# A change to a kernel

A Trainium2 kernel in Tile for eight cores. Each change is traced through the code before it is run; then its result is given, and at the end why.

## The inputs

From the reference program:

~~~python
kernel_name = 'mk_seq_preln_d1_jaxref_r8_f2b9a6'
_drawn_inputs = setup_float32
def setup_float32(seed: int=0):
    np.random.seed(seed)
    _w = jnp.asarray
    def _L0_attn_setup():
        import jax, jax.numpy as jnp
        import numpy as np
        D_MODEL = 256
        N_HEADS = 16
        N_KV = 4
        GROUP = N_HEADS // N_KV
        D_K = D_MODEL // N_HEADS
        D_V = D_MODEL // N_KV
        THETA = 10000.0
        Q_DIM = N_HEADS * D_K
        K_DIM = N_KV * D_K
        V_DIM = N_KV * D_V
        def _apply_rope(t, sin, cos):
            half = t.shape[-1] // 2
            x1, x2 = (t[..., :half], t[..., half:])
            rot = jnp.concatenate([-x2, x1], axis=-1)
            return t * cos + rot * sin
        key = jax.random.key(0)
        k1, k2, k3 = jax.random.split(key, 3)
        x = jax.random.normal(k1, (2, 256, D_MODEL), dtype=jnp.float32)
        W_attn = jax.random.normal(k2, (D_MODEL, Q_DIM + K_DIM + V_DIM), dtype=jnp.float32) * 0.02
        W_out = jax.random.normal(k3, (N_HEADS * D_V, D_MODEL), dtype=jnp.float32) * 0.02
        b_out = jnp.zeros((D_MODEL,), dtype=jnp.float32)
        return {'x': x, 'W_attn': W_attn, 'W_out': W_out, 'b_out': b_out}
    _L0_attn_in = _L0_attn_setup()
    def _L0_ffn_setup():
        import jax, jax.numpy as jnp
        import numpy as np
        EPS = 1e-08
        def _quantize(w):
            gamma = jnp.mean(jnp.abs(w))
            return jnp.clip(jnp.round(w / (gamma + EPS)), -1.0, 1.0)
        def _bitlinear(x, w):
            return jnp.matmul(x, _quantize(w).T)
        key = jax.random.key(0)
        k1, k2, k3, k4 = jax.random.split(key, 4)
        d, h = (256, 704)
        x = jax.random.normal(k1, (4, 256, d), dtype=jnp.float32)
        w1 = jax.random.normal(k2, (h, d), dtype=jnp.float32)
        w2 = jax.random.normal(k3, (h, d), dtype=jnp.float32)
        w3 = jax.random.normal(k4, (d, h), dtype=jnp.float32)
        return {'x': x, 'w1': w1, 'w2': w2, 'w3': w3}
    _L0_ffn_in = _L0_ffn_setup()
    _d = {'L0_attn_x': _L0_attn_in['x'], 'L0_attn_W_attn': _L0_attn_in['W_attn'], 'L0_attn_W_out': _L0_attn_in['W_out'], 'L0_attn_b_out': _L0_attn_in['b_out'], 'L0_ffn_w1': _L0_ffn_in['w1'], 'L0_ffn_w2': _L0_ffn_in['w2'], 'L0_ffn_w3': _L0_ffn_in['w3']}
    _x0 = _d['L0_attn_x']
    _d['L0_attn_x'] = jax.random.normal(jax.random.fold_in(jax.random.key(0), 1), (1, 2048, 256), dtype=_x0.dtype)
    del _x0
    return _d
def setup_float32(seed=0):
    import zlib
    import numpy as np
    out = dict(_drawn_inputs(seed))
    spreads = {'L0_attn_b_out': (0.0, 0.304)}
    factors = {'L0_attn_W_attn': 6.77, 'L0_attn_W_out': 7.555}
    for name, (base, spread) in spreads.items():
        noise = np.random.default_rng([zlib.crc32(name.encode()), seed]).standard_normal(out[name].shape)
        drawn = base * np.exp(spread * noise) if base else spread * noise
        out[name] = jnp.asarray(drawn.astype(out[name].dtype))
    for name, factor in factors.items():
        out[name] = (out[name] * factor).astype(out[name].dtype)
    return out
def setup_inputs():
    return {k: jnp.asarray(v).astype(jnp.bfloat16) for k, v in setup_float32(0).items()}
~~~

## The kernel

This version passes the check below. Lines that stand in the diff are not repeated here, as marked.

~~~python
# ... lines 1 to 3 stand in the diff
F32 = mybir.dt.float32
BF16 = mybir.dt.bfloat16
F16 = mybir.dt.float16
ALU = mybir.AluOpType
ACTF = mybir.ActivationFunctionType
ENG = mybir.EngineType
D = 256
NH = 16
NG = 4
L = 2048
HID = 704
# ... lines 15 to 21 stand in the diff
        "L0_ffn_w1": (CORES, None),
        "L0_ffn_w2": (CORES, None),
        "L0_ffn_w3": (CORES, None),
    }
def _rope_table():
    inv = 1.0 / 10000.0 ** (np.arange(0, 16, 2, dtype=np.float32) / np.float32(16))
    fr = np.arange(L, dtype=np.float32)[:, None] * inv[None, :].astype(np.float32)
    s, c = np.sin(fr), np.cos(fr)
    return np.concatenate([c, c, -s, s], axis=1).astype(np.float32)
def _ap(view, offset, dims):
    return bass.AP(view.tensor, view.offset + offset, [list(view.ap[0])] + [list(d) for d in dims])
def kernel(tc, ins, outs):
    nc = tc.nc
    out = outs[0]
    x_d = ins["L0_attn_x"][0]
# ... lines 37 to 60 stand in the diff
        w2s = cp.tile([88, D], BF16, name="w2s")
        w3s = cp.tile([32, HID], BF16, name="w3s")
        xb = cp.tile([128, 2, D], F32, name="xb")
        nhalf = cp.tile([128, 1], F32, name="nhalf")
        onesf = cp.tile([128, 128], F32, name="onesf")
        send = [cp.tile([128, 384], BF16, name=f"send{t}") for t in range(2)]
# ... lines 67 to 119 stand in the diff
                rs = wk.tile([128, 1], F32, name="rs")
                nc.vector.bn_stats(out=st[:], in_=src)
                nc.vector.bn_aggr(out=mv[:], in_=st[:])
# ... lines 123 to 150 stand in the diff
                    nc.tensor.matmul(pqq, xT[:, k], wq, start=k == 0, stop=False, skip_group_check=True)
                    nc.tensor.matmul(
                        pq[:, 256:320], xT[:, k], wa[:, k, 256:320], start=False, stop=k == 1, skip_group_check=True
# ... lines 154 to 195 stand in the diff
            def compact():
                for i in range(1, 8):
                    for t in range(2):
                        src = recv[t][:, bass.ds(slots[i], 1)].rearrange("p r f -> p (r f)")
                        nc.vector.tensor_copy(out=kc[t][:, i], in_=src[:, 0:128].bitcast(F16))
# ... lines 201 to 212 stand in the diff
                        o = n * 176 + k * 88
                        nc.tensor.transpose(p[:, o : o + 88], w[:, k * 128 : (k + 1) * 128], ident[0:88, 0:88])
                for b in range(HB):
                    m = min(128, HID - b * 128)
                    o = 352 + b * 32
                    nc.tensor.transpose(p[0:m, o : o + 32], w3s[:, b * 128 : b * 128 + m], ident[0:32, 0:32])
                nc.vector.tensor_copy(out=wsend[:, 0:512], in_=p[:, 0:512])
                nc.vector.tensor_copy(out=wsend[0:64, 512:544], in_=p[0:64, 512:544])
                bcast(wrecv, wsend, 2)
            def weights_quant():
                tot = wk.tile([128, 3], F32, name="tot")
                nc.vector.tensor_reduce(
                    out=tot[:],
                    in_=wrecv[:, :, 544:550].bitcast(F32).rearrange("p r c -> p c r"),
# ... lines 227 to 234 stand in the diff
                nc.vector.tensor_scalar(out=th[:], in0=pg[:, 0:3], scalar1=0.5 * inv, scalar2=0.5e-8, op0=ALU.mult, op1=ALU.add)
                nc.vector.tensor_scalar(out=nth[:], in0=th[:], scalar1=-1.0, scalar2=None, op0=ALU.mult)
                def quant(dst, src, n):
                    shape = [128] + list(src.shape[1:])
                    neg = wk.tile([128, 8, 88], BF16, name="neg")
                    sz = int(np.prod(shape[1:]))
                    nv = neg[:].rearrange("p a b -> p (a b)")[:, 0:sz].rearrange("p (a b) -> p a b", b=shape[2])
                    nc.vector.tensor_scalar(out=nv, in0=src, scalar1=nth[:, n : n + 1], scalar2=None, op0=ALU.is_lt)
                    nc.vector.scalar_tensor_tensor(
                        out=dst, in0=src, scalar=th[:, n : n + 1], in1=nv, op0=ALU.is_gt, op1=ALU.subtract
                    )
                for n, dst in enumerate((w1q, w2q)):
# ... lines 247 to 336 stand in the diff
                for k in range(2):
                    nc.tensor.transpose(py[:, k], yn[:, k * 128 : (k + 1) * 128], identh[:])
# ... lines 339 to 359 stand in the diff
                        nc.scalar.activation(out=th[0:m, lo:hi], in_=pf[0:m, lo:hi], func=ACTF.Tanh, scale=0.5)
                        nc.vector.scalar_tensor_tensor(
                            out=hid[0:m, 2 * pr + lo : 2 * pr + hi],
                            in0=th[0:m, lo:hi],
                            scalar=1.0,
                            in1=pf[0:m, 2 + lo : 2 + hi],
                            op0=ALU.add,
# ... lines 367 to 424 stand in the diff
~~~

## The check

Each version is built for the chip and then run in the instruction-level simulator with its race detector on. The run must end, and the outputs must be finite and agree with the reference within bounds. A version can fail by a data race, a semaphore race, a deadlock, NaN or inf, wrong values, a read of memory that it has not written, or a refusal by the build. The simulator fills memory that was never written with NaN and refuses most reads of bytes that still belong to an earlier tile. Tile gives a tile its slot at its first write; tiles of one tag take their slots in the order in which the code first writes them, while other ready work may be reordered; a deadlock over slots is found when the kernel is built.

## Change 1, to the kernel above

~~~diff
--- before.py
+++ after.py
@@ -1,3 +1,4 @@
+from collections import deque
 import numpy as np
 import concourse.bass as bass
 from concourse import mybir
@@ -15,7 +16,6 @@
 NCORE = 8
 CORES = ("core_a", "core_b", "hbm")
 HB = 6
-BANKS = ((0, 6), (6, 12), (12, 16))
 def input_shard_spec():
     return {
         "L0_attn_x": (None, CORES, None),
@@ -37,24 +37,23 @@
     wa_d, wo_d, bo_d = ins["L0_attn_W_attn"], ins["L0_attn_W_out"], ins["L0_attn_b_out"]
     w1_d, w2_d, w3_d = ins["L0_ffn_w1"], ins["L0_ffn_w2"], ins["L0_ffn_w3"]
     rope_d = nc.inline_tensor(_rope_table(), name="rope_tab")
-    id_d = nc.inline_tensor(np.eye(128, dtype=np.float32), name="ident_tab")
+    id_d = nc.inline_tensor(np.eye(128, dtype=np.float16), name="ident_tab")
     pid_s = nc.sync.partition_id()
     pid_v = nc.vector.partition_id()
     slots = [None] + [nc.vector.snap((pid_v + i) % 8) for i in range(1, 8)]
     with (
         tc.sbuf_pool(name="const", bufs=1) as cp,
-        tc.sbuf_pool(name="pt", bufs=5) as ptp,
+        tc.sbuf_pool(name="pt", bufs=4) as ptp,
         tc.sbuf_pool(name="wk", bufs=2) as wk,
         tc.psum_pool(name="psS", bufs=2) as psS,
         tc.psum_pool(name="psA", bufs=1) as psA,
     ):
-        x_sb = cp.tile([128, 2, D], BF16, name="x_sb")
+        x_sb = [cp.tile([128, D], BF16, name=f"x_sb{t}") for t in range(2)]
         wa = cp.tile([128, 2, 576], BF16, name="wa")
         rope = cp.tile([128, 2, 32], F32, name="rope")
         ident = cp.tile([128, 128], BF16, name="ident")
         identh = cp.tile([128, 128], F16, name="identh")
         zero = cp.tile([128, 512], BF16, name="zero")
-        identf = cp.tile([128, 128], F32, name="identf")
         wo = cp.tile([128, 8, D], BF16, name="wo")
         bo = cp.tile([128, D], BF16, name="bo")
         w1s = cp.tile([88, D], BF16, name="w1s")
@@ -67,53 +66,56 @@
         recv = [cp.tile([128, 8, 384], BF16, name=f"recv{t}") for t in range(2)]
         kc = [cp.tile([128, 8, 128], F16, name=f"kc{t}") for t in range(2)]
         vc = [cp.tile([128, 8, 4, 65], BF16, name=f"vc{t}") for t in range(2)]
-        qz = [cp.tile([128, 4, 512], F16, name=f"qz{t}") for t in range(2)]
+        qz = [[cp.tile([128, 512], F16, name=f"qz{t}{g}") for g in range(4)] for t in range(2)]
+        own_p = {}
         wsend = cp.tile([128, 552], BF16, name="wsend")
         wrecv = cp.tile([128, 8, 552], BF16, name="wrecv")
         w1q = cp.tile([128, 2, HID], BF16, name="w1q")
         w2q = cp.tile([128, 2, HID], BF16, name="w2q")
         w3q = cp.tile([128, HB, D], BF16, name="w3q")
+        cT = [cp.tile([128, 8, 128], BF16, name=f"cT{t}") for t in range(2)]
         res = [cp.tile([128, D], BF16, name=f"res{t}") for t in range(2)]
         resr = [cp.tile([128, 8, D], BF16, name=f"resr{t}") for t in range(2)]
-        nc.sync.dma_start(out=x_sb[:], in_=x_d.rearrange("(t p) d -> p t d", p=128))
+        nc.sync.dma_start(out=x_sb[0][:], in_=x_d[0:128, :])
         nc.scalar.dma_start(out=wa[:], in_=wa_d[:, :].rearrange("(k p) n -> p k n", p=128))
-        nc.sync.dma_start(out=identf[:], in_=id_d[:, :])
+        nc.sync.dma_start(out=x_sb[1][:], in_=x_d[128:256, :])
+        nc.scalar.dma_start(out=identh[:], in_=id_d[:, :])
         nc.sync.dma_start(
             out=rope[:],
             in_=rope_d[:, :].rearrange("(r t p) c -> p r t c", p=128, t=2)[:, bass.ds(pid_s, 1)].rearrange("p r t c -> p (r t) c"),
         )
-        nc.scalar.dma_start(out=w1s[:], in_=w1_d[:, :])
+        nc.sync.dma_start(out=w1s[:], in_=w1_d[:, :])
         nc.sync.dma_start(out=w2s[:], in_=w2_d[:, :])
         nc.sync.dma_start(out=w3s[:], in_=w3_d[:, :])
         nc.sync.dma_start(out=bo[:], in_=bo_d[:].unsqueeze(0).to_broadcast([128, D]))
         nc.sync.dma_start(out=wo[:], in_=wo_d[:, :].rearrange("(b p) n -> p b n", p=128))
         rot = [[cp.tile([128, 640], F16, name=f"rot{t}{n}") for n in range(2)] for t in range(2)]
-        for t in range(2):
-            for n in range(2):
-                nc.gpsimd.memset(rot[t][n][:], 0.0)
-        nc.vector.memset(zero[:], 0.0)
-        for t in range(2):
-            nc.gpsimd.memset(qz[t][:].bitcast(F32), 0.0)
-        nc.vector.memset(nhalf[:], -0.5)
-        nc.vector.memset(onesf[:], 1.0)
-        nc.scalar.activation(out=wk.tile([128, 1], F32, name="warm")[:], in_=nhalf[:], func=ACTF.Exp)
-        for t in range(2):
-            nc.vector.memset(vc[t][:, :, :, 64:65], 1.0)
-        nc.vector.memset(wsend[:], 0.0)
-        nc.vector.tensor_copy(out=identh[:], in_=identf[:])
-        nc.vector.tensor_copy(out=ident[:], in_=identf[:])
+        for n in range(2):
+            nc.gpsimd.memset(rot[0][n][:].bitcast(F32), 0.0)
+        for g in range(4):
+            nc.gpsimd.memset(qz[0][g][:].bitcast(F32), 0.0)
         cc_ctx = tc.collective(
             replica_groups=[list(range(8))],
             shared_outs=[recv[0][:], recv[1][:], wrecv[:], resr[0][:], resr[1][:]],
             sems=5,
         )
-        with cc_ctx as cc, tc.manual_schedule(engines={ENG.PE, ENG.Activation}):
+        with cc_ctx as cc, tc.manual_schedule(engines={ENG.PE, ENG.Activation, ENG.DVE}):
+            nc.vector.memset(zero[:], 0.0)
+            nc.vector.memset(nhalf[:], -0.5)
+            nc.scalar.activation(out=wk.tile([128, 1], F32, name="warm")[:], in_=nhalf[:], func=ACTF.Exp)
+            nc.vector.memset(onesf[:], 1.0)
+            for t in range(2):
+                nc.vector.memset(vc[t][:, :, :, 64:65], 1.0)
             def bcast(dst, src, k):
                 inc = cc.remote_dma_broadcast_einops(
                     dst[:].bitcast(mybir.dt.uint16), src[:].bitcast(mybir.dt.uint16), remote_sem=cc.sems[k], repeat="R p f -> S p R f"
                 )
                 cc.wait_inc(cc.sems[k], inc, acquire=[dst[:]])
-            def layernorm_stats(src, nm):
+            def warm_pe(n):
+                w = psS.tile([128, 2, 512], F32, name="S")
+                for _ in range(n):
+                    nc.tensor.matmul(w[:, 0], zero[:, 0:128], zero[:], start=True, stop=True, skip_group_check=True)
+            def layernorm_stats(src):
                 st = wk.tile([128, 6], F32, name="st")
                 mv = wk.tile([128, 2], F32, name="mv")
                 ve = wk.tile([128, 1], F32, name="ve")
@@ -123,28 +125,23 @@
                 nc.vector.tensor_scalar(out=ve[:], in0=mv[:, 1:2], scalar1=1e-5, scalar2=None, op0=ALU.add)
                 nc.gpsimd.tensor_tensor(out=rs[:], in0=ve[:], in1=nhalf[:], op=ALU.pow)
                 return mv, rs
-            ln = []
-            xcs = []
-            for t in range(2):
-                mv, rs = layernorm_stats(x_sb[:, t], f"ln{t}")
+            rs_x = {}
+            def front_ln(t):
+                mv, rs_x[t] = layernorm_stats(x_sb[t][:])
                 xc = wk.tile([128, D], F16, name="xc")
-                nc.vector.tensor_scalar(out=xc[:], in0=x_sb[:, t], scalar1=mv[:, 0:1], scalar2=None, op0=ALU.subtract)
-                ln.append(rs)
-                xcs.append(xc)
-            def front_T(t):
-                p = psA.tile([128, 2, 128], F16, name="xT", tag="acc2" if t == 0 else "m")
+                nc.vector.tensor_scalar(out=xc[:], in0=x_sb[t][:], scalar1=mv[:, 0:1], scalar2=None, op0=ALU.subtract)
+                p = psA.tile([128, 2, 128], F16, name="xT", tag=("m", "po")[t])
                 for k in range(2):
-                    nc.tensor.transpose(p[:, k], xcs[t][:, k * 128 : (k + 1) * 128], identh[:])
+                    nc.tensor.transpose(p[:, k], xc[:, k * 128 : (k + 1) * 128], identh[:])
                 xT = wk.tile([128, 2, 128], F16, name="xTs")
-                nc.vector.tensor_copy(out=xT[:], in_=p[:])
-                return xT
+                return p, xT
             def front_qkv(t, xT):
                 if t == 0:
                     big = psS.tile([128, 2, 512], F32, name="S")
                     pq, pv = big[:, 0], big[:, 1]
                 else:
-                    pq = psA.tile([128, 512], F32, name="acc0")[:]
-                    pv = psA.tile([128, 512], F32, name="acc1")[:]
+                    pq = psA.tile([128, 512], F32, name="pq", tag="acc0")[:]
+                    pv = psA.tile([128, 512], F32, name="pv", tag="acc1")[:]
                 for k in range(2):
                     wq = wa[:, k, 0:256].rearrange("p (g j d) -> p j g d", g=4, j=4)
                     pqq = pq[:, 0:256].rearrange("p (j g d) -> p j g d", g=4, j=4)
@@ -154,42 +151,46 @@
                     )
                 for k in range(2):
                     nc.tensor.matmul(pv[:, 0:256], xT[:, k], wa[:, k, 320:576], start=k == 0, stop=k == 1)
-                rs = ln[t]
-                t1, t2 = rot[t]
-                qv = pq[:, 0:320].rearrange("p (h c) -> p h c", c=16)
-                t1v = t1[:].rearrange("p (h c) -> p h c", c=32)[:, :, 0:16]
-                t2v = t2[:].rearrange("p (h c) -> p h c", c=32)[:, :, 0:16]
-                cosb = rope[:, t, 0:16].unsqueeze(1).to_broadcast([128, 20, 16])
-                s0 = rope[:, t, 16:24].unsqueeze(1).to_broadcast([128, 20, 8])
-                s1 = rope[:, t, 24:32].unsqueeze(1).to_broadcast([128, 20, 8])
-                nc.vector.scalar_tensor_tensor(out=t1v, in0=qv, scalar=rs[:], in1=cosb, op0=ALU.mult, op1=ALU.mult)
-                nc.vector.scalar_tensor_tensor(out=t2v[:, :, 0:8], in0=qv[:, :, 8:16], scalar=rs[:], in1=s0, op0=ALU.mult, op1=ALU.mult)
-                nc.vector.scalar_tensor_tensor(out=t2v[:, :, 8:16], in0=qv[:, :, 0:8], scalar=rs[:], in1=s1, op0=ALU.mult, op1=ALU.mult)
-                if t == 0:
-                    nc.scalar.activation(out=send[t][:, 128:384], in_=pv[:, 0:256], func=ACTF.Copy, scale=rs[:])
-                else:
-                    nc.vector.tensor_scalar(out=send[t][:, 128:384], in0=pv[:, 0:256], scalar1=rs[:], scalar2=None, op0=ALU.mult)
-                return t1, t2
-            def front_rot(t, t1, t2):
-                if t == 0:
-                    big = psS.tile([128, 2, 512], F32, name="S")
-                    pq, pk = big[:, 0], big[:, 1, 0:128]
-                else:
-                    pq = psA.tile([128, 512], F32, name="acc2")[:]
-                    pk = psA.tile([128, 512], F32, name="m")[:, 0:128]
-                for n, tt in enumerate((t1, t2)):
-                    lk = tt[:, 512:640]
-                    nc.tensor.matmul(pk, lk, identh[:], start=n == 0, stop=n == 1)
-                nc.vector.tensor_copy(out=send[t][:, 0:128].bitcast(F16), in_=pk)
-                bcast(recv[t], send[t], t)
+                return pq, pv
+            def rope_part(t, pq, lo, hi):
+                n = hi - lo
+                rs = rs_x[t]
+                qv = pq[:, 16 * lo : 16 * hi].rearrange("p (h c) -> p h c", c=16)
+                t1v = rot[t][0][:, 32 * lo : 32 * hi].rearrange("p (h c) -> p h c", c=32)
+                t2v = rot[t][1][:, 32 * lo : 32 * hi].rearrange("p (h c) -> p h c", c=32)
+                cosb = rope[:, t, 0:16].unsqueeze(1).to_broadcast([128, n, 16])
+                s0 = rope[:, t, 16:24].unsqueeze(1).to_broadcast([128, n, 8])
+                s1 = rope[:, t, 24:32].unsqueeze(1).to_broadcast([128, n, 8])
+                nc.vector.scalar_tensor_tensor(
+                    out=t1v[:, :, 0:16], in0=qv, scalar=rs[:], in1=cosb, op0=ALU.mult, op1=ALU.mult
+                )
+                nc.vector.scalar_tensor_tensor(
+                    out=t2v[:, :, 0:8], in0=qv[:, :, 8:16], scalar=rs[:], in1=s0, op0=ALU.mult, op1=ALU.mult
+                )
+                nc.vector.scalar_tensor_tensor(
+                    out=t2v[:, :, 8:16], in0=qv[:, :, 0:8], scalar=rs[:], in1=s1, op0=ALU.mult, op1=ALU.mult
+                )
+            def rot_k(t):
+                pk = psA.tile([128, 512], F32, name="pk", tag="po")[:, 0:128]
+                for n in range(2):
+                    nc.tensor.matmul(pk, rot[t][n][:, 512:640], identh[:], start=n == 0, stop=n == 1)
+                return pk
+            def rot_q(t):
+                pqt = psA.tile([128, 512], F32, name="pqt", tag="m")[:]
                 for j in range(4):
-                    for n, tt in enumerate((t1, t2)):
-                        lq = tt[:, 128 * j : 128 * j + 128]
-                        nc.tensor.matmul(pq[:, j * 128 : (j + 1) * 128], lq, identh[:], start=n == 0, stop=n == 1)
-                for g in range(4):
-                    pr = slice(32 * g, 32 * g + 32)
-                    eng = nc.scalar.copy if (t == 0 and g % 2 == 0) else nc.vector.tensor_copy
-                    eng(out=qz[t][pr, g], in_=pq[pr, :])
+                    for n in range(2):
+                        nc.tensor.matmul(
+                            pqt[:, j * 128 : (j + 1) * 128],
+                            rot[t][n][:, 128 * j : 128 * j + 128],
+                            identh[:],
+                            start=n == 0,
+                            stop=n == 1,
+                        )
+                return pqt
+            def put_q(t, g, pqt, eng):
+                pr = slice(32 * g, 32 * g + 32)
+                eng(out=qz[t][g][pr, :], in_=pqt[pr, :])
+            def own_v(t):
                 nc.vector.tensor_copy(
                     out=vc[t][:, 0, :, 0:64], in_=send[t][:, 128:384].rearrange("p (g e) -> p g e", e=64)
                 )
@@ -201,12 +202,14 @@
                         nc.vector.tensor_copy(
                             out=vc[t][:, i, :, 0:64], in_=src[:, 128:384].rearrange("p (g e) -> p g e", e=64)
                         )
-            def weights_send():
+            def weights_sums():
+                nc.gpsimd.memset(wsend[:].bitcast(F32), 0.0)
                 sums = wsend[:, 544:550].bitcast(F32)
                 for n, (w, np_) in enumerate(((w1s, 88), (w2s, 88), (w3s, 32))):
                     nc.vector.tensor_reduce(
                         out=sums[0:np_, n : n + 1], in_=w[:], axis=mybir.AxisListType.X, op=ALU.add, apply_absolute_value=True
                     )
+            def weights_send():
                 p = psA.tile([128, 544], BF16, name="wT", tag="m")
                 for n, w in enumerate((w1s, w2s)):
                     for k in range(2):
@@ -227,8 +230,10 @@
                     axis=mybir.AxisListType.X,
                     op=ALU.add,
                 )
-                pg = psA.tile([128, 512], F32, name="m")
+                yield
+                pg = psA.tile([128, 512], F32, name="pg", tag="m")
                 nc.tensor.matmul(pg[:, 0:3], onesf[:], tot[:], start=True, stop=True)
+                yield
                 th = wk.tile([128, 3], F32, name="th")
                 nth = wk.tile([128, 3], F32, name="nth")
                 inv = 1.0 / float(HID * D)
@@ -247,90 +252,111 @@
                     for k in range(2):
                         o = n * 176 + k * 88
                         quant(dst[:, k].rearrange("p (r i) -> p r i", i=88), wrecv[:, :, o : o + 88], n)
+                        yield
                 for b in range(HB):
                     o = 352 + b * 32
                     quant(w3q[:, b].rearrange("p (r i) -> p r i", i=32), wrecv[:, :, o : o + 32], 2)
+                    if b % 2:
+                        yield
                 for t in range(2):
-                    nc.gpsimd.tensor_tensor(out=xb[:, t], in0=x_sb[:, t], in1=bo[:], op=ALU.add)
+                    nc.gpsimd.tensor_tensor(out=xb[:, t], in0=x_sb[t][:], in1=bo[:], op=ALU.add)
             def emit_S(item):
-                ph, t, i, half = item
                 s = psS.tile([128, 2, 512], F32, name="S")
-                for gg in range(2):
-                    g = 2 * half + gg
-                    k = send[t][:, 0:128].bitcast(F16) if i == 0 else kc[t][:, i]
-                    nc.tensor.matmul(s[:, gg], k, qz[ph][:, g], start=True, stop=True)
+                if item[0] == "own":
+                    _, ph, t, half = item
+                    for gg in range(2):
+                        nc.tensor.matmul(
+                            s[:, gg], send[t][:, 0:128].bitcast(F16), qz[ph][2 * half + gg][:], start=True, stop=True
+                        )
+                else:
+                    _, ph, g, i = item
+                    for t in range(2):
+                        nc.tensor.matmul(s[:, t], kc[t][:, i], qz[ph][g][:], start=True, stop=True)
                 return s
             def emit_exp(item, s):
-                ph, t, i, half = item
-                if ph == 1 and i == 0:
-                    p = cp.tile([128, 1024], BF16, name=f"pB{t}{half}")
+                if item[0] == "own":
+                    p = cp.tile([128, 1024], BF16, name="own_p%d%d%d" % item[1:])
+                    own_p[item[1:]] = p
                 else:
                     p = ptp.tile([128, 1024], BF16, name="P")
                 nc.scalar.activation(out=p[:], in_=s[:].rearrange("p a b -> p (a b)"), func=ACTF.Exp, scale=0.25)
                 return p
             accs = {}
-            def get_acc(ph):
-                if ph not in accs:
-                    accs[ph] = [psA.tile([128, 512], F32, name=f"acc{b}") for b in range(3)]
-                return accs[ph]
-            def emit_PV(item, p):
-                ph, t, i, half = item
-                acc = get_acc(ph)
-                for hh in range(8):
-                    h = 8 * half + hh
-                    b = next(n for n, (lo, hi) in enumerate(BANKS) if lo <= h < hi)
-                    o = (h - BANKS[b][0]) * 65
-                    first = t == 0 and i == 0
-                    last = t == 1 and i == 7
+            def pv4(ph, g, p, off, t, i, last=False):
+                first = (ph, g) not in accs
+                if first:
+                    accs[ph, g] = psA.tile([128, 512], F32, name="acc", tag=f"acc{g % 2}")
+                for j in range(4):
                     nc.tensor.matmul(
-                        acc[b][:, o : o + 65],
-                        p[:, hh * 128 : (hh + 1) * 128],
-                        vc[t][:, i, h // 4, :],
-                        start=first and h == BANKS[b][0],
+                        accs[ph, g][:, j * 65 : j * 65 + 65],
+                        p[:, off + j * 128 : off + (j + 1) * 128],
+                        vc[t][:, i, g, :],
+                        start=first and j == 0,
                         stop=last,
                         skip_group_check=True,
                     )
-            def epilogue(ph):
-                tail = ph == 1
-                acc = get_acc(ph)
-                ctx = wk.tile([128, NH, 64], BF16, name="ctx")
-                rl = wk.tile([128, NH], F32, name="rl")
-                for b, (lo, hi) in enumerate(BANKS):
-                    n = hi - lo
-                    av = acc[b][:, 0 : n * 65].rearrange("p (h e) -> p h e", e=65)
-                    nc.vector.reciprocal(out=rl[:, lo:hi].unsqueeze(2), in_=av[:, :, 64:65])
-                    nc.vector.tensor_tensor(
-                        out=ctx[:, lo:hi],
-                        in0=av[:, :, 0:64],
-                        in1=rl[:, lo:hi].unsqueeze(2).to_broadcast([128, n, 64]),
-                        op=ALU.mult,
+            def pv_own(ph, g):
+                for t in range(2):
+                    pv4(ph, g, own_p[ph, t, g // 2], (g % 2) * 512, t, 0)
+            def pv_item(item, p):
+                _, ph, g, i = item
+                for t in range(2):
+                    pv4(ph, g, p, t * 512, t, i, last=i == 7)
+            po_t = {}
+            def group_ep(ph, g, tail=False):
+                av = accs[ph, g][:, 0:260].rearrange("p (h e) -> p h e", e=65)
+                rl = wk.tile([128, 4], F32, name="rl")
+                nc.vector.reciprocal(out=rl[:].unsqueeze(2), in_=av[:, :, 64:65])
+                ctx = [wk.tile([128, 2, 64], BF16, name=f"ctx{u}") for u in range(2)]
+                for u in range(2):
+                    if tail and u:
+                        for h in range(2):
+                            nc.scalar.activation(
+                                out=ctx[1][:, h], in_=av[:, 2 + h, 0:64], func=ACTF.Copy, scale=rl[:, 2 + h : 3 + h]
+                            )
+                    else:
+                        nc.vector.tensor_tensor(
+                            out=ctx[u][:],
+                            in0=av[:, 2 * u : 2 * u + 2, 0:64],
+                            in1=rl[:, 2 * u : 2 * u + 2].unsqueeze(2).to_broadcast([128, 2, 64]),
+                            op=ALU.mult,
+                        )
+                yield
+                yield
+                if tail:
+                    pTs = [psA.tile([128, 128], BF16, name="ctxT", tag="m"), psA.tile([128, 128], BF16, name="ctxT", tag="acc0")]
+                else:
+                    pT = psA.tile([128, 2, 128], BF16, name="ctxT", tag="m")
+                    pTs = [pT[:, 0], pT[:, 1]]
+                for u in range(2):
+                    nc.tensor.transpose(pTs[u][:], ctx[u][:].rearrange("p h e -> p (h e)"), ident[:]) if tail else nc.tensor.transpose(
+                        pTs[u], ctx[u][:].rearrange("p h e -> p (h e)"), ident[:]
                     )
-                yield
-                pT = psA.tile([128, 8, 128], BF16, name="ctxT", tag="m")
-                cT = wk.tile([128, 8, 128], BF16, name="ctxTs")
-                for c in range(4):
-                    for u in range(2):
-                        blk = 2 * c + u
-                        nc.tensor.transpose(
-                            pT[:, blk], ctx[:, 2 * blk : 2 * blk + 2].rearrange("p h e -> p (h e)"), ident[:]
-                        )
-                    yield
-                for c in range(2):
-                    eng = nc.scalar.copy if (tail and c == 1) else nc.vector.tensor_copy
-                    eng(out=cT[:, 4 * c : 4 * c + 4], in_=pT[:, 4 * c : 4 * c + 4])
-                yield
-                po = psA.tile([128, 512], F32, name="m")
-                for blk in range(8):
-                    nc.tensor.matmul(po[:, 0:256], cT[:, blk], wo[:, blk], start=blk == 0, stop=blk == 7)
-                    if blk % 2:
-                        yield
+                if tail:
+                    nc.vector.tensor_copy(out=cT[ph][:, 2 * g], in_=pTs[0][:])
+                    nc.scalar.copy(out=cT[ph][:, 2 * g + 1], in_=pTs[1][:])
+                else:
+                    nc.vector.tensor_copy(out=cT[ph][:, 2 * g : 2 * g + 2], in_=pT[:])
+                yield
+                yield
+                if g == 0:
+                    po_t[ph] = psA.tile([128, 512], F32, name="po")
+                for u in range(2):
+                    blk = 2 * g + u
+                    nc.tensor.matmul(po_t[ph][:, 0:256], cT[ph][:, blk], wo[:, blk], start=blk == 0, stop=blk == 7)
+                yield
+            def ffn(ph, tail=False):
+                po = po_t[ph]
                 y = wk.tile([128, D], F32, name="y")
                 nc.vector.tensor_tensor(out=y[:], in0=po[:, 0:256], in1=xb[:, ph], op=ALU.add)
-                mv, rs = layernorm_stats(y[:], f"l2{ph}")
+                mv, rs = layernorm_stats(y[:])
                 yn = wk.tile([128, D], F16, name="yn")
                 nc.vector.tensor_scalar(
                     out=yn[:], in0=y[:], scalar1=mv[:, 0:1], scalar2=rs[:], op0=ALU.subtract, op1=ALU.mult
                 )
+                if tail:
+                    warm_pe(8)
+                yield
                 yield
                 yield
                 py = psA.tile([128, 2, 128], F16, name="yT", tag="m")
@@ -339,21 +365,25 @@
                 yT = wk.tile([128, 2, 128], F16, name="yTs")
                 nc.vector.tensor_copy(out=yT[:], in_=py[:])
                 yield
+                yield
                 hid = wk.tile([128, HB, 128], F16, name="hid")
+                if tail:
+                    sA = psS.tile([128, 2, 512], F32, name="S")
+                    sB = psS.tile([128, 2, 512], F32, name="S")
                 for pr in range(3):
-                    if tail and pr:
-                        pf = psA.tile([128, 4, 128], F32, name="pf", tag=f"acc{pr}")
+                    if tail:
+                        pf = (sA[:, 0], sA[:, 1], sB[:, 0])[pr].rearrange("p (a b) -> p a b", b=128)
                     else:
-                        pf = psA.tile([128, 4, 128], F32, name="pf", tag="m")
-                    for n, wq in enumerate((w1q, w2q)):
-                        for u in range(2):
-                            b = 2 * pr + u
-                            m = min(128, HID - b * 128)
+                        pf = psA.tile([128, 4, 128], F32, name="pf", tag="m")[:]
+                    for u in range(2):
+                        b = 2 * pr + u
+                        m = min(128, HID - b * 128)
+                        for n, wq in enumerate((w1q, w2q)):
                             for k in range(2):
                                 nc.tensor.matmul(
                                     pf[0:m, 2 * n + u], wq[:, k, b * 128 : b * 128 + m], yT[:, k], start=k == 0, stop=k == 1
                                 )
-                        yield
+                            yield
                     th = wk.tile([128, 2, 128], BF16, name="tanh")
                     parts = ((0, 2, 128),) if pr < 2 else ((0, 1, 128), (1, 2, 64))
                     for lo, hi, m in parts:
@@ -367,58 +397,97 @@
                             op1=ALU.mult,
                         )
                     yield
-                p3 = psA.tile([128, 512], F32, name="m")
+                p3 = sB[:, 1] if tail else psA.tile([128, 512], F32, name="p3", tag="m")[:]
                 for b in range(HB):
                     m = min(128, HID - b * 128)
                     nc.tensor.matmul(p3[:, 0:256], hid[0:m, b], w3q[0:m, b], start=b == 0, stop=b == HB - 1)
-                    if b % 2:
-                        yield
+                    yield
                 nc.vector.scalar_tensor_tensor(
                     out=res[ph][:], in0=p3[:, 0:256], scalar=0.5, in1=y[:], op0=ALU.mult, op1=ALU.add
                 )
                 bcast(resr[ph], res[ph], 3 + ph)
-                nc.sync.dma_start(
-                    out=out[0].rearrange("(r t p) d -> p t r d", t=2, p=128)[:, ph], in_=resr[ph][:]
-                )
-                yield
-            own = lambda ph: [(ph, t, 0, h) for t in range(2) for h in range(2)]
-            rem = lambda ph: [(ph, t, i, h) for i in range(1, 8) for t in range(2) for h in range(2)]
-            items = own(0) + own(1) + rem(0) + rem(1)
+                nc.sync.dma_start(out=out[0].rearrange("(r t p) d -> p t r d", t=2, p=128)[:, ph], in_=resr[ph][:])
+                yield
+            items = [("own", ph, t, h) for ph in range(2) for t in range(2) for h in range(2)]
+            items += [("rem", ph, g, i) for ph in range(2) for g in range(4) for i in range(1, 8)]
             ss, ps = {}, {}
-            warm = psS.tile([128, 2, 512], F32, name="S")
-            for _ in range(9):
-                nc.tensor.matmul(warm[:, 0], zero[:, 0:128], zero[:], start=True, stop=True, skip_group_check=True)
-            xT0 = front_T(0)
-            tt0 = front_qkv(0, xT0)
-            xT1 = front_T(1)
-            front_rot(0, *tt0)
+            warm_pe(7)
+            p0, xT0 = front_ln(0)
+            nc.vector.tensor_copy(out=xT0[:], in_=p0[:])
+            pq0, pv0 = front_qkv(0, xT0)
+            p1, xT1 = front_ln(1)
+            nc.vector.tensor_copy(out=xT1[:], in_=p1[:])
+            rope_part(0, pq0, 0, 20)
+            nc.scalar.activation(out=send[0][:, 128:384], in_=pv0[:, 0:256], func=ACTF.Copy, scale=rs_x[0][:])
+            pq1, pv1 = front_qkv(1, xT1)
+            pk0 = rot_k(0)
+            pqt0 = rot_q(0)
+            nc.vector.tensor_copy(out=send[0][:, 0:128].bitcast(F16), in_=pk0)
+            bcast(recv[0], send[0], 0)
+            put_q(0, 0, pqt0, nc.scalar.copy)
+            put_q(0, 1, pqt0, nc.vector.tensor_copy)
             ss[0] = emit_S(items[0])
+            for n in range(2):
+                nc.gpsimd.memset(rot[1][n][:].bitcast(F32), 0.0)
+            rope_part(1, pq1, 16, 20)
+            put_q(0, 2, pqt0, nc.scalar.copy)
+            put_q(0, 3, pqt0, nc.vector.tensor_copy)
             ss[1] = emit_S(items[1])
-            tt1 = front_qkv(1, xT1)
-            front_rot(1, *tt1)
-            compact()
-            weights_send()
-            delayed = []
-            ep = None
+            pk1 = rot_k(1)
+            nc.vector.tensor_copy(out=send[1][:, 0:128].bitcast(F16), in_=pk1)
+            for g in range(4):
+                nc.gpsimd.memset(qz[1][g][:].bitcast(F32), 0.0)
+            nc.vector.tensor_scalar(
+                out=send[1][:, 128:384], in0=pv1[:, 0:256], scalar1=rs_x[1][:], scalar2=None, op0=ALU.mult
+            )
+            bcast(recv[1], send[1], 1)
+            rope_part(1, pq1, 0, 16)
+            state = {}
+            def after_q1():
+                pqt1 = rot_q(1)
+                for g in range(4):
+                    put_q(1, g, pqt1, nc.vector.tensor_copy)
+                own_v(0)
+                own_v(1)
+                nc.vector.tensor_copy(out=ident[:], in_=identh[:])
+                weights_sums()
+            work = deque()
+            def step():
+                if work:
+                    try:
+                        next(work[0])
+                    except StopIteration:
+                        work.popleft()
+                        step()
             for n, it in enumerate(items):
-                if n == 24:
-                    weights_quant()
                 ps[n] = emit_exp(it, ss.pop(n))
                 if n + 2 < len(items):
                     ss[n + 2] = emit_S(items[n + 2])
-                if it[0] == 1 and it[2] == 0:
-                    delayed.append((it, ps.pop(n)))
-                else:
-                    if it[0] == 1 and delayed:
-                        ep = epilogue(0)
-                        next(ep)
-                        for d in delayed:
-                            emit_PV(*d)
-                        delayed = []
-                    emit_PV(it, ps.pop(n))
-                    if ep is not None:
-                        next(ep, None)
-            for _ in ep:
+                if n == 0:
+                    after_q1()
+                if n == 4:
+                    weights_send()
+                    compact()
+                    pv_own(0, 0)
+                if n == 6:
+                    pv_own(0, 1)
+                    work.append(weights_quant())
+                if it[0] == "rem":
+                    _, ph, g, i = it
+                    if (ph, g) not in accs:
+                        pv_own(ph, g)
+                    pv_item(it, ps.pop(n))
+                    if i == 7 and (ph, g) != (1, 3):
+                        cur = work.popleft() if work else None
+                        work.appendleft(group_ep(ph, g))
+                        if cur is not None:
+                            work.appendleft(cur) if False else work.insert(1, cur)
+                        if (ph, g) == (0, 3):
+                            work.append(ffn(0))
+                    step()
+            while work:
+                step()
+            for _ in group_ep(1, 3, tail=True):
                 pass
-            for _ in epilogue(1):
+            for _ in ffn(1, tail=True):
                 pass
~~~

### Trace

1. The hunks, in order.
- `deque` is imported and `BANKS` dropped.
- `id_d` becomes float16 and loads straight into `identh`. `identf` goes, pool `pt` drops to 4, and `x_sb` and `qz` split into lists.
- `own_p` and `cT` are added. The memsets move between gpsimd and the manual block, and DVE joins `manual_schedule`.
- `warm_pe`, `front_ln`, `rope_part`, `rot_k`, `rot_q`, `put_q` and `own_v` replace the front. Tags are `m`, `po`, `acc0`, `acc1` in `psA` (bufs=1) and `S` in `psS` (bufs=2).
- The weight code is split: `weights_sums` moves the `wsend` memset to gpsimd, and `weights_quant` becomes a generator.
- Attention goes per (ph, g), with `accs` under `acc{g%2}`. `group_ep` and `ffn` are generators, run one `next` per item through the `work` deque.

2. PSUM and SBUF space. `S` takes 2 slots of 4096 bytes, 4 banks. `m`, `po`, `acc0` and `acc1` take one bank each. The total is 8 of 8. In SBUF, `own_p` holds 8 tiles of 2 KiB against 4 `pB` tiles before. `pt` gives back 2 KiB, `identf` 512 bytes, and the old `ctx` pair 4 KiB less 1 KiB. Growth is a few KiB, and the visible large tiles (`recv` 12 KiB, `wrecv` 8.6 KiB, `qz` 8 KiB, `resr` 8 KiB) are far below 208 KiB.

3. Are `identh` and `ident` written before use? `identh` comes by DMA from a float16 table, so no cast is involved. `ident` is copied in `after_q1` at n=0, and its first reader is `weights_send` at n=4. Both are ordered.

4. Do the zero halves of `rot[1]` and `qz[1]` exist in time? `rot[1]` is memset on gpsimd in the code before `rope_part(1, pq1, 16, 20)`. `qz[1]` is memset before `after_q1` runs `put_q(1, g, ...)`. The first reader of `qz[1]` is `emit_S(items[4])`, issued at n=2. Tile orders each writer before its reader, so this closes. `rot_k(1)` reads only columns 512:640, which heads 16 to 20 fill.

5. Tags in the front. `m`: xT(0), pqt0, pqt1, wT. `po`: xT(1), pk0, pk1. In every case the DVE or ScalarE reader of the older tile is written before the first write of the next. `acc0` holds pq1, whose last reader `rope_part(1, pq1, 0, 16)` precedes `pv_own(0, 0)` at n=4. `acc1` holds pv1, read before `pv_own(0, 1)` at n=6. The S slots go warm, big, ss[0], ss[1], and big's readers come before ss[1]. No stall here.

6. `put_q` reads pqt0 from ScalarE and VectorE in one bank. The Trainium skill's PSUM page says two engines on one bank and quadrant collide. The slices are different 32-partition quadrants, and Tile also serialises same-bank pairs.

7. `own_p` keys. `item[1:]` is (ph, t, half), and `pv_own` reads `own_p[ph, t, g // 2]` at offset `(g % 2) * 512`. At n=4, items 0 to 3 are exponentiated; `pv_own(1, 0)` comes at n=36. Fine. `compact()` at n=4 precedes `emit_S(items[8])` at n=6.

8. Does accumulation survive in `accs`? `start=first and j == 0` clears the bank once, and the other columns find clear bits and overwrite. The page on PSUM allows this with disjoint columns, and they are 65 apart.

9. The deque, with real item numbers. Own items are n=0..7. Remote groups: (0,0) 8..14, (0,1) 15..21, (0,2) 22..28, (0,3) 29..35, (1,0) 36..42, (1,1) 43..49, (1,2) 50..56, (1,3) 57..63. Each remote item calls `step()` once. At i == 7 the running generator is taken out, `group_ep` goes in front, and `work.insert(1, cur)` puts the old one behind it.
`weights_quant`: n=8 reduce, n=9 `pg`, n=10 th and first quant, through n=13. At n=14 it is preempted with `pg` already read, so `m` is free. It resumes at n=19, 20, 26 and ends with `xb` at n=27.

10. `group_ep` yields five times: ctx, empty, transposes plus copy, empty, output matmul. The sixth `next` raises StopIteration, and `step()` then advances the next generator. `ctxT` is filled and read inside one `next`, so it is harmless itself. `acc` slots: `pv_own(0, 2)` at n=22 needs accs[0,0], whose readers were written at n=14. `pv_own(1, 0)` at n=36 needs accs[0,2], read at n=28. Closed.

11. Question: can a preemption find `ffn(0)` holding `m`? `ffn` is appended at n=35 behind `group_ep(0, 3)`, which uses n=35..39. At n=40 it stops and `ffn` runs its next 1 (y, stats, yn). n=41 is next 2. n=42 has i == 7 and preempts; `group_ep(1, 0)` uses 42..46. n=47 is next 3, n=48 is next 4 (py, transposes, `yT` copy). n=49 preempts; `group_ep(1, 1)` uses 49..53. n=54 is next 5, the empty yield. n=55 is next 6: `hid`, then `pf = psA.tile([128, 4, 128], F32, name="pf", tag="m")[:]` and the first matmul pair (u=0, n=0), then `yield` inside the `n` loop. n=56 has i == 7 for (1, 2) and `(ph, g) != (1, 3)`, so it preempts again.

12. From there: n=56 next 1, n=57 next 2, n=58 next 3 of `group_ep(1, 2)`: `pT = psA.tile([128, 2, 128], BF16, name="ctxT", tag="m")`, with a PE transpose as first write. `m` has one slot, owned by `pf`. The rest of `pf`'s matmuls and its Tanh and multiply readers come only when `ffn` resumes, at n=61 and after. PE is under `manual_schedule`, so its stream is code order: the transpose precedes the remaining `pf` matmuls. The transpose waits for `pf`'s release, and that release waits for matmuls behind the transpose.

13. Could one miscounted yield remove it? `pf` is open from its first matmul until its last reader, through next 10 for pr=0. One `next` fewer before n=56 would leave it closed, so the count was retaken. Three yields follow `yn`, two follow the `yT` copy, and `group_ep` has five. The next 6 at n=55 stands. Reordering cannot help, since PE order is fixed and tiles of one tag are first written in code order.

14. The tail: `ctxT` on `acc0`, `sA`/`sB` on `S`, and one po per ph come later and cannot matter earlier than step 12. The remote waits in `bcast` have unseen engine placement, but sends depend only on local data.

15. Forecast: the cycle on tag `m` between `ffn(0)`'s `pf` and `group_ep(1, 2)`'s `ctxT` is certain on every schedule and is met while building. No earlier fault was found, so a deadlock is expected.

Verdict before the run: it deadlocks (chance of passing: 5 in 100).

### Result

The version deadlocked.

~~~text
concourse.bass_interp.DeadlockException: Deadlock detected!
Tile ctxT_1267 (needed by I-1268, InstMatmult from kernel.py::332) is waiting for a slot of tag 'm' of pool 'psA' (bufs=1); all of that tag's slots are held by pf_1210.
If the tiles on a line above must be live at the same time, raise bufs= for their tag or give some of them another tag.
Core 0, ins I-1269, InstMatmult from kernel.py::332 deadlocked waiting for instruction I-1268, InstMatmult from kernel.py::332 to start in instruction I-1269
Core 0, ins I-1270, InstTensorCopy from kernel.py::339 deadlocked waiting for instruction I-1269, InstMatmult from kernel.py::332 to complete in instruction I-1270
Core 0, ins I-1270, InstTensorCopy from kernel.py::339 deadlocked waiting for instruction I-1268, InstMatmult from kernel.py::332 to complete in instruction I-1270
Core 0, ins I-1274, InstMatmult from kernel.py::274 deadlocked waiting for instruction I-1269, InstMatmult from kernel.py::332 to start in instruction I-1274
Core 0, ins I-1275, InstMatmult from kernel.py::274 deadlocked waiting for instruction I-1274, InstMatmult from kernel.py::274 to start in instruction I-1275
Core 0, ins I-1276, InstMatmult from kernel.py::290 deadlocked waiting for instruction I-1275, InstMatmult from kernel.py::274 to start in instruction I-1276
Core 0, ins I-1277, InstMatmult from kernel.py::290 deadlocked waiting for instruction I-1276, InstMatmult from kernel.py::290 to start in instruction I-1277
Core 0, ins I-1278, InstMatmult from kernel.py::290 deadlocked waiting for instruction I-1277, InstMatmult from kernel.py::290 to start in instruction I-1278
Core 0, ins I-1279, InstMatmult from kernel.py::290 deadlocked waiting for instruction I-1277, InstMatmult from /opt
~~~

## Trying a fix

Steps 11 and 12 found it: pf_1210 is the tile that ffn(0) leaves open on tag m, and ctxT_1267, first written by I-1268, is group_ep(1, 2)'s transpose. A repair must leave no yield inside an m tile's life; p3 has the same slip. The message is cut.

~~~diff
--- before.py
+++ after.py
@@ -384,5 +384,4 @@
                                     pf[0:m, 2 * n + u], wq[:, k, b * 128 : b * 128 + m], yT[:, k], start=k == 0, stop=k == 1
                                 )
-                            yield
                     th = wk.tile([128, 2, 128], BF16, name="tanh")
                     parts = ((0, 2, 128),) if pr < 2 else ((0, 1, 128), (1, 2, 64))
@@ -402,5 +401,4 @@
                     m = min(128, HID - b * 128)
                     nc.tensor.matmul(p3[:, 0:256], hid[0:m, b], w3q[0:m, b], start=b == 0, stop=b == HB - 1)
-                    yield
                 nc.vector.scalar_tensor_tensor(
                     out=res[ph][:], in0=p3[:, 0:256], scalar=0.5, in1=y[:], op0=ALU.mult, op1=ALU.add
~~~

Each pf and p3 is now filled and read within one next, so no preemption finds m held. The pf steps fall at n=55, 61 and 62, p3 at n=63, after the three group_ep runs; acc and po readers keep their places. No space is added. What remains is a fault behind the deadlock, in the remote sends or the numerics, since the old run never got past this point; none shows in the printed code. Chance of passing: 84 in 100.

The patched version passed the check.

The run confirms that the two hunks together clear the deadlock and that no second fault hid behind it; the patched version was not run on a chip. The patch cures the fault and gives up interleaving inside each `pf` and `p3`. "must leave no yield inside an m tile's life" is too strong: `pg` keeps one (n=9 to 10), unpreempted but worth mending. `p3`'s hunk is precaution: from n=63 nothing preempts.

## Why change 1 failed

A one-slot tile must not be left open at a `yield` if something that writes its tag can come before its last reader and the tile's release then waits for work behind that write. The rule follows from Tile's slots and from the code order of PE under `manual_schedule`. Before the change `epilogue` was the only generator: no other could be put in front of it, and the items between its trips wrote no tile of tag `m`.

On a chip. The build stops while the instructions are being ordered, so no program exists and nothing reaches a chip.

The trace in hindsight. Steps 11 and 12 decided it, and their recount holds.

Four side remarks are false, and none carries the verdict.
- Step 1, "run one `next` per item": own items run none, and a trip that ends a generator calls `next` on the following one too, as steps 9 and 10 use.
- Step 4, columns "which heads 16 to 20 fill": heads 16 to 19 fill 16 of each 32 columns; the memset supplies the rest.
- Step 14, "one po per ph come later": `po` is first written at n=18 and n=46, both before n=58. It is harmless, since ph 0's is read at n=40.
- Step 14, "sends depend only on local data": this is true of `send` and `wsend`, but `res` is computed from received keys, values and weights. It is harmless, since the data of the earlier sends needs nothing from a peer. The waits also have no engine placement to see, since `cc.wait_inc` as called only declares a count and holds no engine.

The message settles step 13's doubt about a miscounted yield. The patched version leaves the preemption at n=56 in place, but `pf` is already read by then.

To carry over. When generators that share a one-slot tag are interleaved in a fixed engine order, list every `yield` between a tile's first write and its last reader. Then count trips to see whether another generator put in front there, or the main loop itself, can write the same tag.
